# A change to a kernel

A Trainium2 kernel in Tile. Each change is traced through the code before it is run; then its result is given, and at the end why.

## The inputs

From the reference program:

~~~python
kernel_name = 'mk_prb_d1_jaxref_r4_7dc0e7'
~~~

The reference program's inputs, by name, type and shape:

~~~text
L0_attn_inputs_q: float32 [1, 4096, 256]
L0_attn_wq: float32 [256, 256]
L0_attn_bq: float32 [256]
L0_attn_aq: float32 [1]
L0_attn_wk: float32 [256, 256]
L0_attn_bk: float32 [256]
L0_attn_ak: float32 [1]
L0_attn_wv: float32 [256, 256]
L0_attn_bv: float32 [256]
L0_attn_av: float32 [1]
L0_attn_wo: float32 [256, 256]
L0_attn_bo: float32 [256]
L0_ffn_wqkv: float32 [2, 256, 1536]
L0_ffn_q_scale: float32 [2, 64]
L0_ffn_k_scale: float32 [2, 64]
L0_ffn_wo: float32 [2, 512, 256]
L0_ffn_ln_g: float32 [2, 256]
L0_ffn_ln_b: float32 [2, 256]
L0_ffn_w1: float32 [2, 256, 1364]
L0_ffn_b1: float32 [2, 1364]
L0_ffn_w2: float32 [2, 682, 256]
L0_ffn_b2: float32 [2, 256]
~~~

## The kernel

This version passes the check below. Parts that the changes do not touch are left out, as marked.

~~~python
import math
from contextlib import ExitStack
import numpy as np
import concourse.bass as bass
import concourse.tile as tile
from concourse import mybir
from concourse.masks import make_identity
from concourse._compat import with_exitstack
F32 = mybir.dt.float32
BF = mybir.dt.bfloat16
I32 = mybir.dt.int32
AF = mybir.ActivationFunctionType
ALU = mybir.AluOpType
AX = mybir.AxisListType
PSUM = bass.MemoryType.PSUM
DRAM = bass.MemoryType.DRAM
S, D, H, DH = 4096, 256, 16, 16
NT = S // 128
NG = S // 512
EPS = 1e-5
FH, FD, WIN, INNER, HID = 8, 64, 128, 512, 682
DEPTH = 2
GT = 256
NGF = S // GT
BIG = -1.0e30
QPARTS = (0, 0, 1, 1, 0, 2, 1, 2)
KPARTS = (0, 1, 0, 1, 2, 0, 2, 1)
LNC = float(np.log(np.sqrt(np.float32(D)) / np.log(np.float32(1 + D))))
EXPLN = "natural_log_exp_and_others"
LAG = 4
R_BUFS = 6
U_BUFS = 2
PRO_LIVE = 6
FFN_SHARE = 1.03
FFN_PRIO = -130
GELU_PRIO = 100
MAX_PRIO = 200
@with_exitstack
def tile_yat_attention_and_local_ffn(ctx: ExitStack, tc: tile.TileContext, io, out):
    nc = tc.nc
    (x, wq, bq, aq, wk, bk, ak, wv, bv, av, wo, bo, wqkv, q_scale, k_scale, fwo, ln_g, ln_b,
     w1, b1, w2, b2, tables, cpack, lmask, spread) = io
    V, A, G, T = nc.vector, nc.scalar, nc.gpsimd, nc.tensor
    cp = ctx.enter_context(tc.tile_pool(name="const", bufs=1))
    dp = ctx.enter_context(tc.tile_pool(name="dram", bufs=1, space=DRAM))
    ps_s = ctx.enter_context(tc.tile_pool(name="ps_s", bufs=3, space=PSUM))
    ps_v = ctx.enter_context(tc.tile_pool(name="ps_v", bufs=1, space=PSUM))
    ps_f = ctx.enter_context(tc.tile_pool(name="ps_f", bufs=1, space=PSUM))
    hq = ctx.enter_context(tc.tile_pool(name="hq", bufs=2))
    A.preload_act_table_set(EXPLN)
    vh = [hq.tile([128, NT, 17], F32, name=f"vh{i}", bufs=1) for i in range(2)]
    for v_ in vh:
        G.memset(v_[:, :, 16:17], 1.0)
    neg1 = cp.tile([3, 128], BF, name="neg1")
    G.memset(neg1, -1.0)
    pav = ps_v.tile([128, 512], F32, name="pv")
    V.memset(pav, 0.0)
    ident = cp.tile([128, 128], F32, name="ident")
    make_identity(nc, ident)
    consts = cp.tile([128, 32 + 17], F32, name="consts")
    nc.sync.dma_start(consts, cpack)
    blk16 = consts[:, 0:32].rearrange("p (c h) -> p c h", c=2)
    sred = consts[:, 32:49]
    one1 = cp.tile([128, 1], F32, name="one1")
    G.memset(one1, 1.0)
    floor = cp.tile([128, 1], F32, name="floor")
    G.memset(floor, 1.0e-9)
    tiny = cp.tile([128, 1], F32, name="tiny")
    G.memset(tiny, 1.0e-37)
    nhalf = cp.tile([128, NT, H], F32, name="nhalf")
    cneg = cp.tile([128, NT, H], F32, name="cneg")
    q_d = [[dp.tile([3, 128, S], BF, name=f"{m}_d{c}") for c in range(2)] for m in "qk"]
    v_d = dp.tile([S, D], F32, name="v_d")
    xres_d = [[dp.tile([GT, D], F32, name=f"xres{l}_{g}") for g in range(NGF)] for l in range(2)]
    xT_d = [[dp.tile([D, GT], F32, name=f"xT{l}_{g}") for g in range(NGF)] for l in range(2)]
    ff_d = [dp.tile([GT, D], F32, name=f"ff_{g}") for g in range(NGF)]
    o_d = [dp.tile([H, 16, 512], F32, name=f"o_{g}") for g in range(NG)]
    den_d = [dp.tile([H, 512], F32, name=f"den_{g}") for g in range(NG)]
    rec_d = [dp.tile([H, 512], F32, name=f"rec_{g}") for g in range(NG)]
    loaded = {}
    def load_k(h):
        c, r = h // 8, 16 * (h % 8)
        t = hq.tile([128, S], BF, name="K")
        for i, p in enumerate(KPARTS):
            nc.sync.dma_start(t[16 * i:16 * i + 16, :], q_d[1][c][p, r:r + 16, :])
        loaded[h] = t
    def load_v(h):
        nc.sync.dma_start(vh[h % 2][:, :, 0:16], v_d[:, h * 16:h * 16 + 16].rearrange("(t p) d -> p t d", p=128))
    def load_q(h, qb):
        c, r = h // 8, 16 * (h % 8)
        t = hq.tile([128, 512], BF, name="Q")
        for i, p in enumerate(QPARTS):
            nc.sync.dma_start(t[16 * i:16 * i + 16, :], q_d[0][c][p, r:r + 16, qb * 512:(qb + 1) * 512])
        loaded[h, qb] = t
    def exp_exact(t, pool):
        z, n_, p_ = (pool.tile([128, 3], F32, name=f"ex{i}") for i in range(3))
        e_ = pool.tile([128, 3], I32, name="exi")
        V.tensor_scalar(z, t, LNC, None, ALU.mult)
        V.tensor_scalar(n_, z, 1.0 / math.log(2.0), 12582912.0, ALU.mult, ALU.add)
        V.tensor_scalar(n_, n_, 12582912.0, None, ALU.subtract)
        V.scalar_tensor_tensor(z, n_, -0.693359375, z, ALU.mult, ALU.add)
        V.scalar_tensor_tensor(z, n_, 2.12194440e-4, z, ALU.mult, ALU.add)
        V.tensor_scalar(p_, z, 1.0 / 40320, 1.0 / 5040, ALU.mult, ALU.add)
        for d in (720, 120, 24, 6, 2, 1, 1):
            V.tensor_tensor(p_, p_, z, ALU.mult)
            V.tensor_scalar(p_, p_, 1.0 / d, None, ALU.add)
        V.tensor_scalar(e_, n_, 8388608.0, 1065353216.0, ALU.mult, ALU.add)
        V.tensor_tensor(t, p_, e_.bitcast(F32), ALU.mult)
    with tc.tile_pool(name="pro", bufs=1) as pp, tc.tile_pool(name="pro2", bufs=2) as p2, \
            tc.tile_pool(name="pro3", bufs=PRO_LIVE) as p3:
        X = pp.tile([128, NT, D], F32, name="X")
        xv = x.rearrange("o (t p) c -> p (o t) c", p=128)
        for i in range(NG):
            nc.sync.dma_start(X[:, 4 * i:4 * i + 4], xv[:, 4 * i:4 * i + 4])
        W, bs, sc, nsc, wn = {}, {}, {}, {}, {}
        scs = pp.tile([128, 3], F32, name="scs")
        nscs = pp.tile([128, 3], F32, name="nscs")
        for nm, w, a in (("k", wk, ak), ("q", wq, aq), ("v", wv, av)):
            W[nm] = pp.tile([128, 2, D], F32, name=f"w{nm}")
            nc.scalar.dma_start(W[nm], w.rearrange("(k p) n -> p k n", p=128))
            sc[nm] = scs[:, "kqv".index(nm):"kqv".index(nm) + 1]
            nc.scalar.dma_start(sc[nm], a.rearrange("(o n) -> o n", o=1).broadcast_to([128, 1]))
        for nm, b in (("k", bk), ("q", bq)):
            bs[nm] = pp.tile([128, 2], F32, name=f"b{nm}")
            nc.scalar.dma_start(bs[nm], b.rearrange("(c p) -> p c", p=128))
        bs["v"] = pp.tile([128, D], F32, name="bv")
        nc.scalar.dma_start(bs["v"], bv.rearrange("(o n) -> o n", o=1).broadcast_to([128, D]))
        ones = pp.tile([128, 128], F32, name="ones")
        G.memset(ones, 1.0)
        st = pp.tile([128, NT, 6], F32, name="st")
        mv = pp.tile([128, NT, 2], F32, name="mv")
        ve = pp.tile([128, NT], F32, name="ve")
        rs = pp.tile([128, NT], F32, name="rs")
        tm = pp.tile([128, NT], F32, name="tm")
        xsq = pp.tile([128, NT], F32, name="xsq")
        ns = {}
        XT = pp.tile([128, 2, S], F32, name="XT")
        XSQ = pp.tile([128, S], F32, name="XSQ")
        normed = set()
        def norm(g):
            ts = slice(4 * g, 4 * g + 4)
            for t in range(4 * g, 4 * g + 4):
                V.bn_stats(st[:, t, :], X[:, t, :])
                V.bn_aggr(mv[:, t, :], st[:, t, :])
            V.tensor_scalar(ve[:, ts], mv[:, ts, 1], EPS, None, ALU.add)
            A.activation(rs[:, ts], ve[:, ts], AF.Ln)
            A.activation(rs[:, ts], rs[:, ts], AF.Exp, scale=-0.5)
            yield
            V.tensor_tensor(tm[:, ts], rs[:, ts], rs[:, ts], ALU.mult)
            V.tensor_tensor(tm[:, ts], tm[:, ts], ve[:, ts], ALU.mult)
            V.tensor_scalar(tm[:, ts], tm[:, ts], -0.5, 1.5, ALU.mult, ALU.add)
            V.tensor_tensor(rs[:, ts], rs[:, ts], tm[:, ts], ALU.mult)
            V.tensor_tensor(tm[:, ts], rs[:, ts], rs[:, ts], ALU.mult)
            V.scalar_tensor_tensor(xsq[:, ts], mv[:, ts, 1], float(D), tm[:, ts], ALU.mult, ALU.mult)
            V.tensor_scalar(xsq[:, ts], xsq[:, ts], EPS, None, ALU.add)
            for t in range(4 * g, 4 * g + 4):
                V.tensor_scalar(X[:, t, :], X[:, t, :], mv[:, t, 0:1], rs[:, t:t + 1], ALU.subtract, ALU.mult)
            pt = ps_s.tile([128, 2, 512], F32, name="pt")
            for t in range(4):
                for c in range(2):
                    T.transpose(pt[:, c, t * 128:(t + 1) * 128], X[:, 4 * g + t, c * 128:(c + 1) * 128], ident)
            yield
            gs = slice(g * 512, (g + 1) * 512)
            A.copy(XT[:, :, gs], pt)
            for z in range(2):
                f = 2 * g + z
# ... lines 167 to 169 left out
            pt = ps_s.tile([128, 512], F32, name="pt")
            for t in range(4):
                T.matmul(pt[:, t * 128:(t + 1) * 128], lhsT=xsq[:, 4 * g + t:4 * g + t + 1].broadcast_to([128, 128]),
                         rhs=ident, start=True, stop=True)
            A.copy(XSQ[:, gs], pt)
            normed.add(g)
        def neg_recip(t):
            e = p3.tile([128, 2, 512], F32, name="e", bufs=3)
            A.activation(e, t, AF.Ln, bias=floor)
            A.activation(e, e, AF.Exp, scale=-1.0)
            yield
            V.tensor_tensor(t, t, e, ALU.mult)
            V.scalar_tensor_tensor(t, t, 2.0, e, ALU.subtract, ALU.mult)
        def yat_qk(nm, g):
            m = "qk".index(nm)
            gs = slice(g * 512, (g + 1) * 512)
            ps = ps_s.tile([128, 2, 512], F32, name="pt")
            for c in range(2):
                for k in range(2):
                    T.matmul(ps[:, c], lhsT=W[nm][:, k, c * 128:(c + 1) * 128], rhs=XT[:, k, gs],
                             start=k == 0, stop=k == 1)
            yield
            y = p3.tile([128, 2, 512], F32, name="y")
            A.activation(y, ps, AF.Square)
            t = p3.tile([128, 2, 512], F32, name="yt")
            V.scalar_tensor_tensor(t, ps, -2.0, XSQ[:, gs].unsqueeze(1).broadcast_to([128, 2, 512]), ALU.mult, ALU.add)
            yield
            for c in range(2):
                A.activation(t[:, c], t[:, c], AF.Relu, bias=wn[nm][:, c:c + 1])
            yield from neg_recip(t)
            V.tensor_tensor(y, y, t, ALU.mult)
            yield
            for c in range(2):
                A.activation(y[:, c], y[:, c], AF.Identity, bias=bs[nm][:, c:c + 1], scale=nsc[nm])
            pb = p2.tile([128, 2, 3, 512], BF, name="pb")
            V.tensor_copy(pb[:, :, 0], y)
            V.tensor_tensor(t, y, pb[:, :, 0], ALU.subtract)
            yield
            A.copy(pb[:, :, 1], t)
            V.tensor_tensor(pb[:, :, 2], t, pb[:, :, 1], ALU.subtract)
            for c in range(2):
                nc.sync.dma_start(q_d[m][c].rearrange("s p n -> p s n")[:, :, gs], pb[:, c])
            A.activation(y, y, AF.Square)
            yield
            pn = ps_f.tile([H, 512], F32, name="pf")
            for c in range(2):
                T.matmul(pn, lhsT=blk16[:, c], rhs=y[:, c], start=c == 0, stop=c == 1)
            yield
            if nm == "k":
                ns[g] = p2.tile([H, 512], F32, name="ns", bufs=3)
                A.copy(ns[g], pn)
                if g == NG - 1:
                    load_q(0, 0)
                    load_k(0)
                return
            V.tensor_tensor(ns[g], ns[g], pn, ALU.add)
            yield
            pn = ps_f.tile([128, 4, H], F32, name="pf")
            for j in range(4):
                T.transpose(pn[:, j], ns[g][:, j * 128:(j + 1) * 128], ident[0:H, 0:H])
            yield
            V.tensor_scalar(nhalf[:, 4 * g:4 * g + 4], pn, 0.5, None, ALU.mult)
            V.tensor_scalar(cneg[:, 4 * g:4 * g + 4], pn, EPS, -0.25, ALU.add, ALU.mult)
        def yat_v(g):
            ps = ps_s.tile([128, 4, D], F32, name="pt")
            for j in range(4):
                for k in range(2):
                    T.matmul(ps[:, j], lhsT=XT[:, k, (4 * g + j) * 128:(4 * g + j + 1) * 128], rhs=W["v"][:, k],
                             start=k == 0, stop=k == 1)
            yield
            y = p3.tile([128, 4, D], F32, name="y")
            A.activation(y, ps, AF.Square)
            t = p3.tile([128, 4, D], F32, name="yt")
            V.scalar_tensor_tensor(t, ps, -2.0, wn["v"].unsqueeze(1).broadcast_to([128, 4, D]), ALU.mult, ALU.add)
            yield
            for j in range(4):
                A.activation(t[:, j], t[:, j], AF.Relu, bias=xsq[:, 4 * g + j:4 * g + j + 1])
            yield from neg_recip(t.rearrange("p t d -> p (t d)").rearrange("p (a b) -> p a b", a=2))
            V.tensor_tensor(y, y, t, ALU.mult)
            V.scalar_tensor_tensor(y, y, nsc["v"], bs["v"].unsqueeze(1).broadcast_to([128, 4, D]), ALU.mult, ALU.add)
            nc.sync.dma_start(v_d[g * 512:(g + 1) * 512, :].rearrange("(t p) d -> p t d", p=128), y)
        first = norm(0)
        next(first)
        next(first)
        for nm in "kqv":
            sqw = p2.tile([128, 2, D], F32, name="sqw")
            A.activation(sqw, W[nm], AF.Square)
            pt = ps_s.tile([128, D], F32, name="pt")
            if nm == "v":
                wn[nm] = pp.tile([128, D], F32, name="wnv")
                for k in range(2):
                    T.matmul(pt, lhsT=ones, rhs=sqw[:, k], start=k == 0, stop=k == 1)
                A.copy(wn[nm], pt)
            else:
                wn[nm] = pp.tile([128, 2], F32, name=f"wn{nm}")
                for c in range(2):
                    for k in range(2):
                        T.matmul(pt[:, c:c + 1], lhsT=sqw[:, k, c * 128:(c + 1) * 128], rhs=ones[:, 0:1],
                                 start=k == 0, stop=k == 1)
                V.tensor_copy(wn[nm], pt[:, 0:2])
        exp_exact(scs, pp)
        V.tensor_scalar(nscs, scs, -1.0, None, ALU.mult)
        for i, nm in enumerate("kqv"):
            V.tensor_scalar(bs[nm], bs[nm], sc[nm], None, ALU.mult)
            nsc[nm] = nscs[:, i:i + 1]
        todo = [(None, first), (None, norm(1))]
        todo += [(0, yat_qk("k", 0))]
        for g in range(NG):
            if g + 2 < NG:
                todo.append((None, norm(g + 2)))
            if g + 1 < NG:
                todo.append((g + 1, yat_qk("k", g + 1)))
            todo += [(g, yat_qk("q", g)), (g, yat_v(g))]
        live = []
        while todo or live:
            while todo and len(live) < PRO_LIVE:
                live.append(todo.pop(0))
            for it in list(live):
                if it[0] is not None and it[0] not in normed:
                    continue
                try:
# ... lines 291 to 293 left out
    hr = ctx.enter_context(tc.tile_pool(name="hr", bufs=R_BUFS))
    hu = ctx.enter_context(tc.tile_pool(name="hu", bufs=U_BUFS))
    hp = ctx.enter_context(tc.tile_pool(name="hp", bufs=2))
    fw = ctx.enter_context(tc.tile_pool(name="fw", bufs=1))
    fa = ctx.enter_context(tc.tile_pool(name="fa", bufs=1))
    fb = ctx.enter_context(tc.tile_pool(name="fb", bufs=2))
    msk = fw.tile([128, 2, 256], F32, name="msk")
    nc.sync.dma_start(msk, lmask.rearrange("b p n -> p b n"))
    kT = fa.tile([128, 4, 3, 128], F32, name="kT")
    va = fa.tile([128, 3, INNER], F32, name="va")
    ut = fw.tile([64, 512], F32, name="ut")
    G.memset(ut, 1.0)
    def ffn():
        for l in range(DEPTH):
            wqkv_s = fw.tile([128, 2, 3 * INNER], F32, name="wqkv_s")
            nc.sync.dma_start(wqkv_s, wqkv[l].rearrange("(k p) n -> p k n", p=128))
            fwo_s = fw.tile([128, 4, D], F32, name="fwo_s")
            nc.sync.dma_start(fwo_s, fwo[l].rearrange("(k p) n -> p k n", p=128))
            w1_s = fw.tile([128, 2, 2 * HID], F32, name="w1_s")
            nc.sync.dma_start(w1_s, w1[l].rearrange("(k p) n -> p k n", p=128))
            w2_s = fw.tile([128, 6, D], F32, name="w2_s")
# ... lines 315 to 317 left out
            b1_s = fw.tile([128, 2, 6], F32, name="b1_s")
# ... lines 319 to 323 left out
            lngb = fw.tile([128, 2, 2], F32, name="lngb")
            nc.sync.dma_start(lngb[:, 0], ln_g[l].rearrange("(c p) -> p c", p=128))
            nc.sync.dma_start(lngb[:, 1], ln_b[l].rearrange("(c p) -> p c", p=128))
            scl = fw.tile([128, 4, FD], F32, name="scl")
            for i, s_ in enumerate((q_scale, k_scale)):
                for z in range(2):
                    nc.sync.dma_start(scl[:, 2 * i + z], s_[l:l + 1, :].broadcast_to([128, FD]))
            xlast = None
            G.memset(kT[:, :, 2], 0.0)
            G.memset(va[:, 2], 0.0)
            def fetch(g):
                hT = fa.tile([128, 2, GT], F32, name="hT")
                nc.sync.dma_start(hT[:, 0], xT_d[l][g][0:128, :])
                nc.sync.dma_start(hT[:, 1, 1:GT], xT_d[l][g][128:256, 0:GT - 1])
                if g:
                    nc.sync.dma_start(hT[:, 1, 0:1], xT_d[l][g - 1][128:256, GT - 1:GT])
                else:
                    G.memset(hT[:, 1, 0:1], 0.0)
                tab = fa.tile([128, 2, 4, FD], F32, name="tab")
                nc.sync.dma_start(tab, tables[g * GT:(g + 1) * GT].rearrange("(t p) f d -> p t f d", p=128))
                return hT, tab
            def rotated(src, tb, qr):
                s3 = src.rearrange("p (h d) -> p h d", h=FH)
                for z in range(2):
                    o, w = (0, 9) if z == 0 else (32, 8)
                    dst = qr[:, o:o + 128 * w].rearrange("p (f h d) -> p f h d", f=2, d=FD)[:, :, 0:FH, 0:32]
                    V.tensor_tensor(dst, s3[:, :, 32 * z:32 * z + 32].unsqueeze(1).broadcast_to([128, 2, FH, 32]),
                                    tb[:, :, 32 * z:32 * z + 32].unsqueeze(2).broadcast_to([128, 2, FH, 32]), ALU.mult)
            def turned(qr, dst):
                pt = ps_f.tile([128, 4, 128], F32, name="pf")
                for c in range(4):
                    for f in range(2):
                        o = 544 * f + c * 128
                        T.matmul(pt[:, c], lhsT=qr[:, o:o + 128], rhs=ident, is_transpose=True, start=f == 0, stop=f == 1)
                A.copy(dst, pt)
            nxt = fetch(0)
            for g in range(NGF):
                hT, tab = nxt
                xres = fa.tile([128, 2, D], F32, name="xres")
# ... lines 363 to 365 left out
                qT = fa.tile([128, 4, GT], F32, name="qT")
                rn = fb.tile([128, 2, 2, FH], F32, name="rn")
                for i in (1, 0):
                    for b in range(2):
                        slot = (2 * g + b) % 3
                        pq = ps_f.tile([128, INNER], F32, name="pf")
# ... lines 372 to 374 left out
                        sq = fa.tile([128, INNER], F32, name="fsq")
                        A.activation(sq, pq, AF.Square)
                        qr = fb.tile([128, 1152], F32, name="qr")
                        if i == 0:
                            rotated(pq, tab[:, b, 0:2], qr)
                        V.tensor_reduce(rn[:, i, b], sq.rearrange("p (h d) -> p h d", h=FH), AX.X, ALU.add)
                        if i == 1:
                            A.activation(rn[:, 1, b], rn[:, 1, b], AF.Ln, bias=tiny)
# ... lines 383 to 397 left out
                for b in range(2):
                    pv = ps_f.tile([128, INNER], F32, name="pf")
# ... lines 400 to 406 left out
                if g % 2 == 0:
                    xm = fa.tile([128, 4, D], F32, name="xm")
                oT = qT
                def looked(c):
                    P = fb.tile([128, 2, 2, 256], F32, name="P")
                    mx = fb.tile([128, 4], F32, name="mx")
                    for e in range(2):
                        r = 64 * e
                        pss = ps_f.tile([128, 2, 256], F32, name="pf")
# ... lines 416 to 431 left out
                    m3 = fb.tile([128, 3, 4], BF, name="fm3")
                    md = fb.tile([128, 4], F32, name="fmd")
# ... lines 434 to 437 left out
                    mT = fb.tile([3, 128, 4], BF, name="qr")
# ... lines 439 to 441 left out
                def summed(c):
                    P, mT = held.pop(c)
                    pT = []
                    for e in range(2):
                        pp_ = ps_f.tile([128, 4, 128], F32, name="pf")
# ... lines 447 to 452 left out
                        pT.append(fb.tile([128, 4, 128], F32, name="pT"))
                        A.activation(pT[e], pp_, AF.Exp, scale=-1.0)
                        yield 480, 0, 640
                    po = ps_f.tile([128, 2, GT], F32, name="pf")
                    for z in (1, 0):
                        for i, (j0, j1) in enumerate(((1, 3), (0, 1), (3, 4))):
                            for e in range(2):
                                lv = one1.broadcast_to([128, 64]) if z else \
                                    va[:, (2 * g + (0, -1, 1)[i]) % 3, (2 * c + e) * 64:(2 * c + e + 1) * 64]
                                o0 = 128 * (i == 2)
                                T.matmul(po[64 * e:64 * e + 64, z, o0:o0 + 128 * (j1 - j0)], lhsT=lv,
                                         rhs=pT[e][:, j0:j1].rearrange("p j n -> p (j n)"), start=i == 0, stop=i == 2)
                        if z:
                            inv = fa.tile([128, GT], F32, name="fsq")
                            A.activation(inv, po[:, 1], AF.Ln)
                            A.activation(inv, inv, AF.Exp, scale=-1.0)
                    V.tensor_tensor(oT[:, c], po[:, 0], inv, ALU.mult)
                    yield 570, 330, 1500
# ... lines 471 to 476 left out
                pw = ps_f.tile([128, 2, D], F32, name="pf")
                for b in range(2):
                    for c in range(4):
                        T.matmul(pw[:, b], lhsT=oT[:, c, b * 128:(b + 1) * 128], rhs=fwo_s[:, c], start=c == 0, stop=c == 3)
                    if b == 0:
                        yield 0, 0, 1720
                V.tensor_tensor(xm[:, 2 * (g % 2):2 * (g % 2) + 2], pw, xres, ALU.add)
                yield 0, 600, 1720
                if g % 2 == 0:
                    continue
                xh = fa.tile([128, 4, D], F32, name="gg")
                nc.sync.dma_start(xh[:, :, 0:128], xm[:, :, 0:128])
                nc.sync.dma_start(xh[1:128, :, 128:256], xm[0:127, :, 128:256])
                nc.sync.dma_start(xh[0:1, 1:4, 128:256], xm[127:128, 0:3, 128:256])
                if xlast is not None:
                    nc.sync.dma_start(xh[0:1, 0, 128:256], xlast)
                else:
                    G.memset(xh[0:1, 0, 128:256], 0.0)
                xlast = fa.tile([1, 128], F32, name="xlast")
                nc.sync.dma_start(xlast, xm[127:128, 3, 128:256])
                yield 0, 0, 0
                st = fa.tile([128, 4, 6], F32, name="fst")
                mv = fa.tile([128, 4, 2], F32, name="fmv")
# ... lines 500 to 502 left out
                rstd = fa.tile([128, 4], F32, name="frs")
                V.tensor_scalar(rstd, mv[:, :, 1], EPS, None, ALU.add)
                A.activation(rstd, rstd, AF.Ln)
                A.activation(rstd, rstd, AF.Exp, scale=-0.5)
                yield 200, 1800, 0
                hn = fa.tile([128, 4, D], F32, name="qT")
                for t in range(4):
                    V.tensor_scalar(hn[:, t], xh[:, t], mv[:, t, 0:1], rstd[:, t:t + 1], ALU.subtract, ALU.mult)
                yield 0, 1100, 0
                h2 = fa.tile([128, 2, 512], F32, name="h2")
                for c in range(2):
                    ph = ps_f.tile([128, 512], F32, name="pf")
                    for t in range(4):
                        T.transpose(ph[:, t * 128:(t + 1) * 128], hn[:, t, c * 128:(c + 1) * 128], ident)
                    V.tensor_scalar(h2[:, c], ph, lngb[:, 0, c:c + 1], lngb[:, 1, c:c + 1], ALU.mult, ALU.add)
                    yield 0, 650, 430
                gg = fa.tile([128, 6, 512], F32, name="gg")
                def up(s_, m):
                    mw = 128 if m < 5 else 42
                    pm = ps_f.tile([128, 512], F32, name="pf")
                    for k in range(2):
                        T.matmul(pm[0:mw], lhsT=w1_s[:, k, s_ * HID + m * 128:s_ * HID + m * 128 + mw],
                                 rhs=h2[:, k], start=k == 0, stop=k == 1)
                    return mw, pm
                for m in (5, 0, 1, 2, 3, 4):
                    mw, pm = up(1, m)
                    V.tensor_scalar(gg[0:mw, m], pm[0:mw], b1_s[0:mw, 1, m:m + 1], None, ALU.add)
                    yield 0, 650, 1720
                with tc.high_priority(offset=GELU_PRIO):
# ... lines 532 to 537 left out
                for m in range(6):
                    mw, pm = up(0, m)
                    dst = gg[:, m] if m < 5 else ut[0:42]
                    V.scalar_tensor_tensor(dst, pm[0:mw], b1_s[0:mw, 0, m:m + 1], gg[0:mw, m], ALU.add, ALU.mult)
                    yield 0, 650, 1720
                xo = fa.tile([128, 4, D], F32, name="qT")
                for z in range(2):
                    pw = ps_f.tile([128, 2, D], F32, name="pf")
                    for j in range(2):
                        t = 2 * z + j
                        for m in range(5):
                            T.matmul(pw[:, j], lhsT=gg[:, m, t * 128:(t + 1) * 128], rhs=w2_s[:, m], start=m == 0, stop=False)
                        T.matmul(pw[:, j], lhsT=ut[0:43, t * 128:(t + 1) * 128], rhs=w2_s[0:43, 5], start=False, stop=True)
                        if j == 0:
                            yield 0, 0, 2580
                    V.tensor_tensor(xo[:, 2 * z:2 * z + 2], pw, xm[:, 2 * z:2 * z + 2], ALU.add)
                    yield 0, 600, 2580
                if l < DEPTH - 1:
                    xoT = fa.tile([128, 2, 512], F32, name="h2")
                    for c in range(2):
                        ph = ps_f.tile([128, 512], F32, name="pf")
                        for t in range(4):
                            T.transpose(ph[:, t * 128:(t + 1) * 128], xo[:, t, c * 128:(c + 1) * 128], ident)
                        V.tensor_copy(xoT[:, c], ph)
                        yield 0, 600, 430
# ... lines 563 to 566 left out
                else:
                    for z in range(2):
                        xres = fa.tile([128, 2, D], F32, name="xres")
                        f = g - 1 + z
                        nc.sync.dma_start(xres, x[0, f * GT:(f + 1) * GT].rearrange("(t p) c -> p t c", p=128))
                        V.tensor_tensor(xo[:, 2 * z:2 * z + 2], xo[:, 2 * z:2 * z + 2], xres, ALU.add)
                        nc.sync.dma_start(ff_d[f].rearrange("(t p) c -> p t c", p=128), xo[:, 2 * z:2 * z + 2])
                    yield 0, 1200, 0
    tiles = [(h, qt) for h in range(H) for qt in range(NT)]
    quads = [(h, qb) for h in range(H) for qb in range(NT // 4)]
    state = {}
    load_v(0)
    mode = {}
    load = [0.0, 0.0]
    def paired(n):
        if n not in mode:
            mode[n] = load[0] > load[1]
            load[0] += 5400 if mode[n] else 7200
            load[1] += 6230 if mode[n] else 4660
        return mode[n]
    def scores(n):
        i, half = divmod(n, 2)
        h, qt = tiles[i]
        if half == 0 and qt == 4 and h + 1 < H:
            load_k(h + 1)
            load_v(h + 1)
        if half == 0 and qt % 4 == 0 and i // 4 + 1 < len(quads):
            load_q(*quads[i // 4 + 1])
        if half == 0:
            state[i] = hp.tile([128, 2], F32, name="mm", bufs=4)
        r_ = hr.tile([128, 2048], F32, name="r")
        Q, K = loaded[h, qt // 4], loaded[h]
        for z in range(2):
            if z:
                yield
            o = half * 2048 + z * 1024
            ps = ps_s.tile([128, 1024], F32, name="pt")
            for j in range(2):
                T.matmul(ps[:, j * 512:(j + 1) * 512], lhsT=Q[:, (qt % 4) * 128:(qt % 4 + 1) * 128],
                         rhs=K[:, o + j * 512:o + (j + 1) * 512], start=True, stop=True)
            A.activation(r_[:, z * 1024:z * 1024 + 1024], ps, AF.Square)
        V.tensor_scalar(r_, r_, nhalf[:, qt, h:h + 1], 0.5 * EPS, ALU.subtract, ALU.subtract)
        u = hu.tile([128, 2048], F32, name="u")
        state[i, half] = r_, u
        if paired(n):
            V.tensor_tensor(u[:, 0:1024], r_[:, 0:1024], r_[:, 1024:2048], ALU.mult)
    def positive(n):
        i, half = divmod(n, 2)
        r_, u = state[i, half]
        if paired(n):
            V.tensor_scalar(u[:, 1024:2048].bitcast(I32), u[:, 0:1024].bitcast(I32), 0x7FFFFFFF, None, ALU.bitwise_and)
        else:
            V.tensor_scalar(u.bitcast(I32), r_.bitcast(I32), 0x7FFFFFFF, None, ALU.bitwise_and)
    def recip(n):
        i, half = divmod(n, 2)
        h, qt = tiles[i]
        mm = state[i]
        r_, u = state[i, half]
        if paired(n):
            z = u[:, 1024:2048]
            A.activation(z, z, AF.Ln)
            A.activation(z, z, AF.Exp, scale=-2.0)
            V.scalar_tensor_tensor(z, z, cneg[:, qt, h:h + 1], u[:, 0:1024], ALU.mult, ALU.mult)
            scale = 1.0
            rv = r_.rearrange("p (s n) -> p s n", s=2)
            zv = z.unsqueeze(1).broadcast_to([128, 2, 1024])
        else:
            A.activation(u, u, AF.Ln)
            A.activation(u, u, AF.Exp, scale=-2.0)
            rv, zv, scale = r_, u, cneg[:, qt, h:h + 1]
        with tc.high_priority(offset=MAX_PRIO):
            V.tensor_tensor_reduce(rv, rv, zv, scale, mm[:, 0:1] if half else -3.0e38, ALU.mult, ALU.max,
                                   mm[:, half:half + 1])
            if half:
                m3 = hp.tile([128, 3], BF, name="m3")
                G.tensor_copy(m3[:, 0:1], mm[:, 1:2])
                G.tensor_tensor(m3[:, 1:2], mm[:, 1:2], m3[:, 0:1], ALU.subtract)
                md = hp.tile([128, 1], F32, name="md")
                G.tensor_tensor(md, mm[:, 1:2], m3[:, 0:1], ALU.subtract)
                G.tensor_tensor(m3[:, 2:3], md, m3[:, 1:2], ALU.subtract)
                mT = hp.tile([3, 128], BF, name="mT", bufs=3)
                for c_ in range(3):
                    nc.sync.dma_start(mT[c_:c_ + 1, :], m3[:, c_:c_ + 1])
                state[i, "m"] = mT
    def soft(i, half):
        h, qt = tiles[i]
        n = 2 * i + half
        r_ = state.pop((i, half))[0]
        swap = paired(n)
        for z in range(2):
            pt = ps_s.tile([128, 1024], F32, name="pt")
            for b in range(2):
                o = 1024 * z + 512 * b
                T.matmul(pt[:, 512 * b:512 * b + 512].rearrange("p (s n) -> p s n", s=4), lhsT=neg1,
                         rhs=state[i, "m"].unsqueeze(1).broadcast_to([3, 4, 128]), start=True, stop=False)
                for j in range(4):
                    T.matmul(pt[:, 512 * b + j * 128:512 * b + (j + 1) * 128], lhsT=r_[:, o + j * 128:o + (j + 1) * 128],
                             rhs=ident, is_transpose=True, start=False, stop=j == 3)
            pe = hp.tile([128, 1024], F32, name="pe", bufs=2)
            A.activation(pe, pt, AF.Exp)
            yield
            flush()
            pend.append((i, half, z, swap, pe))
        if half == 1:
            state.pop(i)
    pend = []
    def flush():
        while pend:
            i, half, z, swap, pe = pend.pop()
            h, qt = tiles[i]
            for j in range(8):
                kt = half * 16 + ((1 - z) if swap else z) * 8 + j
                first = half == 0 and z == 0 and j < 4
                last = half == 1 and z == 1 and j >= 4
                T.matmul(pav[32 * (j % 4):32 * (j % 4) + 17, (qt % 4) * 128:(qt % 4) * 128 + 128], lhsT=vh[h % 2][:, kt, :],
                         rhs=pe[:, j * 128:(j + 1) * 128], start=first, stop=last)
            if half == 1 and z == 1:
                row_done(h, qt)
    def row_done(h, qt):
        if qt % 4 != 3:
            return
        ob = hp.tile([128, 512], F32, name="ob", bufs=1)
        A.copy(ob, pav)
        if (h, qt) == tiles[-1]:
            last_rows(ob)
            return
        pr = ps_f.tile([17, 512], F32, name="pf")
        T.matmul(pr, lhsT=sred, rhs=ob, start=True, stop=True)
        orow = hp.tile([17, 512], F32, name="ob", bufs=1)
        A.copy(orow, pr)
        nc.sync.dma_start(o_d[qt // 4][h], orow[0:16])
        nc.sync.dma_start(den_d[qt // 4][h:h + 1, :], orow[16:17])
        if h == H - 1:
            if qt < NT - 1:
                finals.append(final(qt // 4))
            if qt == NT - 9:
                finals.append(final(NG - 1))
    pace = [0.0]
    def cost(a_, d_, p_):
        return p_ + 0.1 * (a_ + d_)
    fsteps = {(680, 700, 1720): 4, (0, 1900, 0): 4, (480, 0, 860): 8, (680, 2000, 1720): 4, (0, 600, 1720): 6,
              (0, 690, 860): 16, (480, 0, 640): 16, (0, 600, 430): 1, (570, 330, 1500): 8, (0, 0, 1720): 2,
# ... lines 709 to 713 left out
    def fstep():
        if not fdone[0]:
            try:
                with tc.high_priority(offset=FFN_PRIO):
                    a_, d_, p_ = next(ff)
                load[0] += a_
                load[1] += d_
                pace[0] -= cost(a_, d_, p_)
            except StopIteration:
                fdone[0] = True
    late = {}
    def late_load():
        late["wo"] = fw.tile([128, 2, D], F32, name="fwo_s")
        nc.sync.dma_start(late["wo"], wo.rearrange("(k p) n -> p k n", p=128))
        late["bo"] = fw.tile([1, D], F32, name="w2_s")
        nc.sync.dma_start(late["bo"], bo.rearrange("(o n) -> o n", o=1))
        late["spread"] = fw.tile([H, 2, 128], F32, name="wqkv_s")
        nc.sync.dma_start(late["spread"], spread.rearrange("h (c p) -> h c p", c=2))
        late["wo_last"] = fw.tile([16, D], F32, name="scl")
        nc.sync.dma_start(late["wo_last"], wo[D - 16:D, :])
        late["one"] = fw.tile([1, 128], F32, name="w1_s")
        G.memset(late["one"], 1.0)
    ov = out.rearrange("o (t p) c -> p (o t) c", p=128)
    finals = []
    def final(g):
        if not late:
            late_load()
        nh = H if g < NG - 1 else H - 1
        hw = 16 * (nh - 8)
        dn = fb.tile([128, 64], F32, name="pT")
        nc.sync.dma_start(dn[0:8 * nh], den_d[g][0:nh].rearrange("h (a n) -> (h a) n", a=8))
        on = fa.tile([128, 2, 512], F32, name="h2")
        nc.sync.dma_start(on[:, 0], o_d[g][0:8].rearrange("h d n -> (h d) n"))
        nc.sync.dma_start(on[0:hw, 1], o_d[g][8:nh].rearrange("h d n -> (h d) n"))
        fin = fa.tile([128, 4, D], F32, name="qT" if g < NG - 1 else "xm")
# ... lines 749 to 752 left out
        de = fa.tile([H, 512], F32, name="gg")
        nc.sync.dma_start(de[0:nh], rec_d[g][0:nh])
        yield
        for c, w in enumerate((128, hw)):
            pd = ps_f.tile([128, 512], F32, name="pf")
            T.matmul(pd[0:w], lhsT=late["spread"][0:nh, c, 0:w], rhs=de[0:nh], start=True, stop=True)
            V.tensor_tensor(on[0:w, c], on[0:w, c], pd[0:w], ALU.mult)
            yield
        for t2 in range(2):
            pw = ps_f.tile([128, 2, D], F32, name="pf")
            for t in range(2):
                for c, w in enumerate((128, hw)):
                    T.matmul(pw[:, t], lhsT=on[0:w, c, (2 * t2 + t) * 128:(2 * t2 + t + 1) * 128],
                             rhs=late["wo"][0:w, c], start=c == 0, stop=False)
                T.matmul(pw[:, t], lhsT=late["one"], rhs=late["bo"], start=False, stop=True)
            V.tensor_tensor(fin[:, 2 * t2:2 * t2 + 2], fin[:, 2 * t2:2 * t2 + 2], pw, ALU.add)
            yield
        if g < NG - 1:
            nc.sync.dma_start(ov[:, 4 * g:4 * g + 4], fin)
        else:
            late["fin"] = fin
    def last_rows(ob):
# ... lines 775 to 777 left out
        pr = ps_s.tile([128, 1024], F32, name="pt")
        for z, lv in ((1, sred[:, 16:17].broadcast_to([128, 16])), (0, sred[:, 0:16])):
            T.matmul(pr[0:16, 512 * z:512 * z + 512], lhsT=lv, rhs=ob, start=True, stop=True)
        iv = fa.tile([16, 512], F32, name="h2")
        V.reciprocal(iv, pr[0:16, 512:1024])
        on = fa.tile([16, 512], F32, name="gg")
        V.tensor_tensor(on, pr[0:16, 0:512], iv, ALU.mult)
        pw = ps_s.tile([128, 4, D], F32, name="pt")
        for t2 in range(2):
            for t in (2 * t2, 2 * t2 + 1):
                T.matmul(pw[:, t], lhsT=on[:, t * 128:(t + 1) * 128], rhs=late["wo_last"], start=True, stop=True)
            V.tensor_tensor(fin[:, 2 * t2:2 * t2 + 2], fin[:, 2 * t2:2 * t2 + 2], pw[:, 2 * t2:2 * t2 + 2], ALU.add)
            nc.sync.dma_start(ov[:, NT - 4 + 2 * t2:NT - 2 + 2 * t2], fin[:, 2 * t2:2 * t2 + 2])
    def step():
        if not fdone[0]:
            pace[0] += share
            while pace[0] > 0.0 and not fdone[0]:
                fstep()
        elif finals:
            try:
                next(finals[0])
            except StopIteration:
                finals.pop(0)
    NS = 2 * len(tiles)
# ... lines 802 to 823 left out
    half = np.arange(0, FD, 2, dtype=f)
# ... lines 825 to 838 left out
    blk16 = np.concatenate([p[:, None] // 16 + 8 * c == np.arange(16)[None, :] for c in range(2)], 1)
# ... lines 840 to 844 left out
    spread = np.ascontiguousarray(blk16.reshape(128, 2, 16).transpose(2, 1, 0).reshape(16, 256)).astype(f)
    return {"tables": tables, "cpack": cpack, "lmask": lmask, "spread": spread}
_INS = ["L0_attn_inputs_q", "L0_attn_wq", "L0_attn_bq", "L0_attn_aq", "L0_attn_wk", "L0_attn_bk", "L0_attn_ak",
        "L0_attn_wv", "L0_attn_bv", "L0_attn_av", "L0_attn_wo", "L0_attn_bo", "L0_ffn_wqkv", "L0_ffn_q_scale",
        "L0_ffn_k_scale", "L0_ffn_wo", "L0_ffn_ln_g", "L0_ffn_ln_b", "L0_ffn_w1", "L0_ffn_b1", "L0_ffn_w2", "L0_ffn_b2"]
_OUTS = [((1, S, D), "float32")]
def kernel(**inputs):
# ... lines 852 to 859 left out
    for name, a in given:
        arrays[f"in_{name}_dram"] = a
        args.append(nc.dram_tensor(f"in_{name}_dram", a.shape, _mybir.dt.from_np(a.dtype), kind="ExternalInput").ap())
    outs = []
    for i, (shape, dtype) in enumerate(_OUTS):
        dt = _mybir.dt.from_np(_np.dtype(dtype))
        outs.append(nc.dram_tensor(f"out_{i}_dram", shape, dt, kind="ExternalOutput").ap())
# ... lines 867 to 872 left out
~~~

## The check

Each version is built for the chip and then run in the instruction-level simulator with its race detector on. The run must end, and the outputs must be finite and agree with the reference within bounds. A version can fail by a data race, a semaphore race, a deadlock, NaN or inf, wrong values, a read of memory that it has not written, or a refusal by the build. The simulator fills memory that was never written with NaN and refuses most reads of bytes that still belong to an earlier tile. Tile gives a tile its slot at its first write; tiles of one tag take their slots in the order in which the code first writes them, while other ready work may be reordered; a deadlock over slots is found when the kernel is built. The race detector takes semaphore waits and drains, with what follows from them, as order. Queue order serves between TensorE's matmuls and transposes, except in the row-tile case below; on another engine it does not order a compute instruction's write after an earlier compute instruction's read, whatever the distance. It also counts as data races, when nothing orders them, two engines on one PSUM bank and 32-partition quadrant, reads included; two matmuls from different row tiles of one tiling mode into one bank and quadrant; and two Pool instructions in which different Q7 cores both read or both write the same 16 partitions, the cores being counted from each operand's start partition. A wait on an engine's compute instruction covers its earlier compute instructions. Most reads of SBUF or PSUM bytes last written under another tensor's name are refused, padding included.

## Change 1, to the kernel above

~~~diff
--- before.py
+++ after.py
@@ -67,8 +67,6 @@
     G.memset(floor, 1.0e-9)
     tiny = cp.tile([128, 1], F32, name="tiny")
     G.memset(tiny, 1.0e-37)
-    nhalf = cp.tile([128, NT, H], F32, name="nhalf")
-    cneg = cp.tile([128, NT, H], F32, name="cneg")
     q_d = [[dp.tile([3, 128, S], BF, name=f"{m}_d{c}") for c in range(2)] for m in "qk"]
     v_d = dp.tile([S, D], F32, name="v_d")
     xres_d = [[dp.tile([GT, D], F32, name=f"xres{l}_{g}") for g in range(NGF)] for l in range(2)]
@@ -127,6 +125,8 @@
         nc.scalar.dma_start(bs["v"], bv.rearrange("(o n) -> o n", o=1).broadcast_to([128, D]))
         ones = pp.tile([128, 128], F32, name="ones")
         G.memset(ones, 1.0)
+        spr = pp.tile([H, 2, 128], F32, name="spr")
+        nc.sync.dma_start(spr, spread.rearrange("h (c p) -> h c p", c=2))
         st = pp.tile([128, NT, 6], F32, name="st")
         mv = pp.tile([128, NT, 2], F32, name="mv")
         ve = pp.tile([128, NT], F32, name="ve")
@@ -201,6 +201,42 @@
             yield
             for c in range(2):
                 A.activation(y[:, c], y[:, c], AF.Identity, bias=bs[nm][:, c:c + 1], scale=nsc[nm])
+            A.activation(t, y, AF.Square)
+            yield
+            pn = ps_f.tile([H, 512], F32, name="pf")
+            for c in range(2):
+                T.matmul(pn, lhsT=blk16[:, c], rhs=t[:, c], start=c == 0, stop=c == 1)
+            yield
+            if nm == "k":
+                ns[g] = p2.tile([H, 512], F32, name="ns", bufs=3)
+                A.copy(ns[g], pn)
+            else:
+                V.tensor_tensor(ns[g], ns[g], pn, ALU.add)
+                yield
+                pn = ps_f.tile([128, 4, H], F32, name="pf")
+                for j in range(4):
+                    T.transpose(pn[:, j], ns[g][:, j * 128:(j + 1) * 128], ident[0:H, 0:H])
+                nn, z, w = (p2.tile([128, 4, H], F32, name=f"nn{i}") for i in range(3))
+                V.tensor_scalar(nn, pn, 0.5, 0.5 * EPS, ALU.mult, ALU.add)
+                A.activation(z, nn, AF.Ln)
+                A.activation(z, z, AF.Exp, scale=-0.5)
+                yield
+                V.tensor_tensor(w, z, z, ALU.mult)
+                V.tensor_tensor(w, w, nn, ALU.mult)
+                V.tensor_scalar(w, w, -0.5, 1.5, ALU.mult, ALU.add)
+                V.tensor_tensor(z, z, w, ALU.mult)
+                pn = ps_f.tile([H, 512], F32, name="pf")
+                for j in range(4):
+                    T.transpose(pn[:, j * 128:(j + 1) * 128], z[:, j], ident)
+                yield
+                zs = p2.tile([H, 512], F32, name="zs")
+                A.copy(zs, pn)
+                yield
+                ps = ps_s.tile([128, 2, 512], F32, name="pt")
+                for c in range(2):
+                    T.matmul(ps[:, c], lhsT=spr[:, c], rhs=zs, start=True, stop=True)
+                yield
+                V.tensor_tensor(y, y, ps, ALU.mult)
             pb = p2.tile([128, 2, 3, 512], BF, name="pb")
             V.tensor_copy(pb[:, :, 0], y)
             V.tensor_tensor(t, y, pb[:, :, 0], ALU.subtract)
@@ -209,27 +245,9 @@
             V.tensor_tensor(pb[:, :, 2], t, pb[:, :, 1], ALU.subtract)
             for c in range(2):
                 nc.sync.dma_start(q_d[m][c].rearrange("s p n -> p s n")[:, :, gs], pb[:, c])
-            A.activation(y, y, AF.Square)
-            yield
-            pn = ps_f.tile([H, 512], F32, name="pf")
-            for c in range(2):
-                T.matmul(pn, lhsT=blk16[:, c], rhs=y[:, c], start=c == 0, stop=c == 1)
-            yield
-            if nm == "k":
-                ns[g] = p2.tile([H, 512], F32, name="ns", bufs=3)
-                A.copy(ns[g], pn)
-                if g == NG - 1:
-                    load_q(0, 0)
-                    load_k(0)
-                return
-            V.tensor_tensor(ns[g], ns[g], pn, ALU.add)
-            yield
-            pn = ps_f.tile([128, 4, H], F32, name="pf")
-            for j in range(4):
-                T.transpose(pn[:, j], ns[g][:, j * 128:(j + 1) * 128], ident[0:H, 0:H])
-            yield
-            V.tensor_scalar(nhalf[:, 4 * g:4 * g + 4], pn, 0.5, None, ALU.mult)
-            V.tensor_scalar(cneg[:, 4 * g:4 * g + 4], pn, EPS, -0.25, ALU.add, ALU.mult)
+            if nm == "k" and g == NG - 1:
+                load_q(0, 0)
+                load_k(0)
         def yat_v(g):
             ps = ps_s.tile([128, 4, D], F32, name="pt")
             for j in range(4):
@@ -605,7 +623,7 @@
                 T.matmul(ps[:, j * 512:(j + 1) * 512], lhsT=Q[:, (qt % 4) * 128:(qt % 4 + 1) * 128],
                          rhs=K[:, o + j * 512:o + (j + 1) * 512], start=True, stop=True)
             A.activation(r_[:, z * 1024:z * 1024 + 1024], ps, AF.Square)
-        V.tensor_scalar(r_, r_, nhalf[:, qt, h:h + 1], 0.5 * EPS, ALU.subtract, ALU.subtract)
+        V.tensor_scalar(r_, r_, 1.0, None, ALU.subtract)
         u = hu.tile([128, 2048], F32, name="u")
         state[i, half] = r_, u
         if paired(n):
@@ -626,24 +644,24 @@
             z = u[:, 1024:2048]
             A.activation(z, z, AF.Ln)
             A.activation(z, z, AF.Exp, scale=-2.0)
-            V.scalar_tensor_tensor(z, z, cneg[:, qt, h:h + 1], u[:, 0:1024], ALU.mult, ALU.mult)
+            V.scalar_tensor_tensor(z, z, -0.5, u[:, 0:1024], ALU.mult, ALU.mult)
             scale = 1.0
             rv = r_.rearrange("p (s n) -> p s n", s=2)
             zv = z.unsqueeze(1).broadcast_to([128, 2, 1024])
         else:
             A.activation(u, u, AF.Ln)
             A.activation(u, u, AF.Exp, scale=-2.0)
-            rv, zv, scale = r_, u, cneg[:, qt, h:h + 1]
+            rv, zv, scale = r_, u, -0.5
         with tc.high_priority(offset=MAX_PRIO):
-            V.tensor_tensor_reduce(rv, rv, zv, scale, mm[:, 0:1] if half else -3.0e38, ALU.mult, ALU.max,
-                                   mm[:, half:half + 1])
+            V.tensor_tensor_reduce(rv, rv, zv, scale, -3.0e38, ALU.mult, ALU.max, mm[:, half:half + 1])
             if half:
                 m3 = hp.tile([128, 3], BF, name="m3")
-                G.tensor_copy(m3[:, 0:1], mm[:, 1:2])
-                G.tensor_tensor(m3[:, 1:2], mm[:, 1:2], m3[:, 0:1], ALU.subtract)
-                md = hp.tile([128, 1], F32, name="md")
-                G.tensor_tensor(md, mm[:, 1:2], m3[:, 0:1], ALU.subtract)
-                G.tensor_tensor(m3[:, 2:3], md, m3[:, 1:2], ALU.subtract)
+                md = hp.tile([128, 2], F32, name="md")
+                G.tensor_tensor(md[:, 0:1], mm[:, 0:1], mm[:, 1:2], ALU.max)
+                G.tensor_copy(m3[:, 0:1], md[:, 0:1])
+                G.tensor_tensor(m3[:, 1:2], md[:, 0:1], m3[:, 0:1], ALU.subtract)
+                G.tensor_tensor(md[:, 1:2], md[:, 0:1], m3[:, 0:1], ALU.subtract)
+                G.tensor_tensor(m3[:, 2:3], md[:, 1:2], m3[:, 1:2], ALU.subtract)
                 mT = hp.tile([3, 128], BF, name="mT", bufs=3)
                 for c_ in range(3):
                     nc.sync.dma_start(mT[c_:c_ + 1, :], m3[:, c_:c_ + 1])
~~~

### Trace

1. The diff, hunk by hunk.
   - Const pool: `nhalf` and `cneg` go, 2048 bytes per partition each.
   - Prologue: new `spr` [16,2,128] F32, loaded from `spread` on the sync queue.
   - `yat_qk`: the norm block moves ahead of the bf16 split and squares into `t`. For q it forms `nn`, `z = nn^-1/2` and `zs`, spreads them through a `pt` tile and multiplies `y`. New tags are nn0..nn2 and zs (2 slots each), with one more `pf` and one more `pt`. `load_q`/`load_k` move to the generator's end.
   - `scores`: subtracts 1.0 where it subtracted `nhalf`, then `0.5 * EPS`.
   - `recip`: constant -0.5 replaces `cneg`; each half reduces from -3.0e38; Pool joins the two maxima in `md` [128,2].

2. Does the algebra hold? Let n be the summed norms and nn = 0.5n + 0.5·EPS. Before, r = s² - nn and the score was -0.5·nn/r, since `cneg` is -0.25(n+EPS). Now q is multiplied by nn^-1/2, so s'² = s²/nn and r' = s'² - 1. The score -0.5/r' equals -0.5·nn/(s² - nn). In the paired branch z = |r0r1|^-2, then z·(-0.5)·r0r1, and r0 times that gives -0.5/r1. The swapped halves are undone by `swap`, as before. The algebra is the same in exact arithmetic.

3. Does the spread address the right head? `spread` is `blk16` reshaped to (128,2,16) and transposed to (h,c,p), so entry (h,c,p) is 1 where p//16 + 8c = h. `lhsT=spr[:, c]` is [16,128] and `rhs=zs` is [16,512]; the output [128,512] is one bank per c. Row p of chunk c gets `zs[8c + p//16]`, the head of that channel. `T.transpose(pn[:, j*128:...], z[:, j], ident)` turns [128,16] into [16,128]; four fill 512 columns. Shapes agree.

4. Are the operands legal? `V.tensor_tensor(y, y, ps, ALU.mult)` has one PSUM input. `V.tensor_scalar(nn, pn, ...)` reads PSUM and writes SBUF. The Trainium skill's PSUM page forbids Pool any PSUM access; the Pool lines touch only `mm`, `md` and `m3`, all SBUF. All start at partition 0, so core k stays on its own 16 partitions. The max at `md[:, 0:1]` reads both columns of `mm`, written by the two reduces of this row, under the tile's own name.

5. Space in the prologue is near enough to count, with 32-byte padding.
   - Const: 256+512+224+96 = 1088.
   - hq: 2·2176 + 2·8192 + 2·1024 = 22784.
   - pro: X 32768, XT 32768, XSQ 16384, weights 6144, bv and wnv 2048, ones 512, spr 1024, st 768, mv 256, four rows 512, small ones 320: 93504.
   - pro2: sqw 4096, pb 12288, ns 6144, nn0..nn2 1536, zs 4096: 28160.
   - pro3: 24576+24576+12288 = 61440.
   - Sum 206976 against about 212,800, so about 5,900 bytes are left. PSUM stays 6+1+1 banks.

6. Can one `pf` slot lock? For q, the first `pn` is read by the add; the second is written and read in one step; the third is written, then read by `A.copy(zs, pn)` one round later. Another generator's `pf` write falling between waits for that copy. The copy needs only `pn` and a zs slot. A zs is held from that copy to the `spr` matmuls a round later. Successive q generators run the same steps in turn, so when a third q reaches zs the first is past it. The `spr` matmuls need a `pt`; in q its reader, the multiply into `y`, allocates nothing. The readers of the first `ps` in `yat_qk` and of the `ps` in `yat_v` allocate `y`/`yt`, with six slots for at most six live generators. No circle appears.

7. Is `ns[g]` written before q adds to it? Live starts as first, norm(1), k0, norm(2), k1, q0. k0 and q0 both wait on `normed` 0 and take the same number of yields to the norm; k0 runs first in each round. `ns` has 3 slots, and k3 is queued after q0, which frees its `ns` at the four transposes. Is the moved load early? k7 emits its own DMA before `load_q(0, 0)` and `load_k(0)`, and q0 was queued several groups earlier, so Tile records the DRAM write before each read.

8. Does reusing `t` harm anything? It is dead after `y = y*t`; the square is read by the `blk16` matmuls, and `t = y - pb` overwrites it later with a tracked dependency. `y` is scaled before `pb`, so q_d holds the scaled q.

9. Precision of z: `z` comes from Ln and Exp. The ScalarE page of the Trainium skill gives exp errors up to 165 ULP, about 1e-5; one Newton step squares that to about 1e-10, leaving a few fp32 roundings. These enter s'² at roughly 1e-7 to 3e-7, comparable with the former rounding of s² against `nhalf`.

10. What happens where r' is zero? Before, s² - nhalf came first; near cancellation it is exact and a multiple of the ulp of its operands. Then float(5e-6) was subtracted. With nhalf of order 1 the grid is about 6e-8 to 1.2e-7, on which float(5e-6), with bits far finer, does not lie. So r was effectively never exactly 0.

11. Now EPS is rounded into `nn`, and `V.tensor_scalar(r_, r_, 1.0, None, ALU.subtract)` yields exactly 0 whenever the PSUM score is exactly ±1.0 (its fp32 neighbours square to other values). Then `positive` gives 0, Ln(0) is -inf, and `Exp` with scale -2.0 gives +inf; the ScalarE page has special results for ±0 and infinities. The reduce forms 0·inf = NaN in `rv`. In the paired branch u = 0·r1 = 0, and z·u is inf·0 = NaN for both members. Nothing clamps it: `A.activation(u, u, AF.Ln)` has no `floor` bias. `soft` transposes NaN, exponentiates it, and it reaches numerator and denominator.

12. How often can that happen? The pairs number 16·4096·4096 ≈ 2.7e8. A score rounds to 1.0 in a window about 9e-8 wide. With a density of |s'| near 1 of 0.1 to 0.3, 2 to 7 hits are expected; with all |s'| well below 1, none. The drawn values are not printed. The three-part bf16 maximum fits very large scores, meaning r' near 0, since one part serves maxima up to about 1e4; the exact `exp_exact` and three-part q and k also fit a kernel working near cancellation. This is an inference, as `looked` also carries such a split.

13. Weighing: layout, slots, order and algebra close. The open fault is the lost offset that kept the denominator off zero. If scores straddle the pole, NaN in an output is expected before any tolerance question; extra rounding near the pole is a lesser risk. If scores stay small, the version passes, the riskiest access being the third `pf` tile, closed by `A.copy(zs, pn)`. The forecast leans to NaN, with a large remainder for a pass.

Verdict before the run: it produces NaN or inf (chance of passing: 45 in 100).

### Result

The version was refused by the build.

~~~text
AssertionError: tensor_tensor on nc.gpsimd: max with in0 dt.float32, in1 dt.float32 and out dt.float32 has no Pool-engine datapath: with a floating-point out the Pool engine runs only pow, or add, subtract and mult on floating-point inputs (neuron-cc: NCC_IBIR766 "the Pool engine only supports pow/add/subtract/mult for float TensorTensor", or NCC_IXCG966 / NCC_IXCG083 when in0 is a 32- or 64-bit integer); use nc.vector.tensor_tensor
  line 886, in kernel: tile_yat_attention_and_local_ffn(tc, args, outs[0])
  line 836, in tile_yat_attention_and_local_ffn: recip(n)
  line 660, in recip: G.tensor_tensor(md[:, 0:1], mm[:, 0:1], mm[:, 1:2], ALU.max)
~~~

## Trying a fix

The build refuses a `tensor_tensor` `max` issued by `nc.gpsimd`: both inputs and the output are float32, and for a floating-point output Pool's `tensor_tensor` runs only `pow`, `add`, `subtract` and `mult`. Line 660, in `recip`, is `G.tensor_tensor(md[:, 0:1], mm[:, 0:1], mm[:, 1:2], ALU.max)`; 836 and 886 are its callers. The change added it because each half now reduces from -3.0e38, so the row maximum must be joined from both columns of `mm`. Step 4 cleared Pool by memory and partitions, not by operation. The other printed Pool `tensor_tensor` calls are subtractions, which the message allows. A repair can join the two columns on an engine whose `tensor_tensor` has a float `max`, before `m3` is formed. Moving this one line to Vector does so and keeps both independent reductions, where seeding the second half from `mm[:, 0:1]` again would undo part of the change.

~~~diff
--- before.py
+++ after.py
@@ -658,5 +658,5 @@
                 m3 = hp.tile([128, 3], BF, name="m3")
                 md = hp.tile([128, 2], F32, name="md")
-                G.tensor_tensor(md[:, 0:1], mm[:, 0:1], mm[:, 1:2], ALU.max)
+                V.tensor_tensor(md[:, 0:1], mm[:, 0:1], mm[:, 1:2], ALU.max)
                 G.tensor_copy(m3[:, 0:1], md[:, 0:1])
                 G.tensor_tensor(m3[:, 1:2], md[:, 0:1], m3[:, 0:1], ALU.subtract)
~~~

Vector supports this `max`, and Tile orders it after both reductions and before the Pool reads of `md`. No tile, tag or size changes, so the space total stays. The refusal came while the code was being written out, so slot scheduling and all numbers are still untested. The main hidden risk is step 11: a score of exactly ±1.0 makes `r_` zero and the product NaN. The printed inputs do not settle that, so the odds are near even. Chance of passing: 50 in 100.

The patched version produced NaN or inf.

~~~text
NonfiniteError: dt.float32@u_35511_set+1024:[[2048, 128], [1, 1024]]_acted has 1 nonfinite elements, 0.000762939453125%
~~~

### A second try, on top of the first

The first fault is gone: the build accepts the Vector `max`, and one that it hid now shows, the one of step 11. The message names `u` from column 1024 on, 1024 wide, after an activation, with 1 non-finite element, which is 1 of 128·1024. That is the paired branch's `z`, holding `Ln` or `Exp` of `|r0·r1|`. Its product is 0 when a PSUM score is exactly ±1.0: the square is 1.0, and `V.tensor_scalar(r_, r_, 1.0, None, ALU.subtract)` gives 0, so `Ln` gives -inf. The change set this off by dropping the second subtraction, whose `0.5 * EPS` lay off the rounding grid. A repair has to keep `r_` itself off zero. A bias on `Ln` would not serve the member that shares a zero product, since `z·u·r_` would still be 0.

~~~diff
--- before.py
+++ after.py
@@ -624,5 +624,5 @@
                          rhs=K[:, o + j * 512:o + (j + 1) * 512], start=True, stop=True)
             A.activation(r_[:, z * 1024:z * 1024 + 1024], ps, AF.Square)
-        V.tensor_scalar(r_, r_, 1.0, None, ALU.subtract)
+        V.tensor_scalar(r_, r_, 1.0, 1.0e-9, ALU.subtract, ALU.subtract)
         u = hu.tile([128, 2048], F32, name="u")
         state[i, half] = r_, u
~~~

Near 1 the squares step by at least 6e-8, so subtracting 1.0e-9 leaves no zero. Two such values multiply to 1e-18, whose inverse square, 1e36, still fits fp32; their scores reach 5e8, which three bf16 parts hold. EPS stays in `nn`, so the offset adds a negligible bias. The risk left is the pole: rounding decides the sign of a denominator there, and a wrong sign moves all of a row's weight, which may exceed the bounds. Chance of passing: 54 in 100.

The patched version passed the check.

The run confirms that both faults are gone within the check's bounds; the patched version was not run on a chip. Each hunk is supported by its own run: the Vector `max` let the build finish, and the offset removed the non-finite element. The patch cures both. It gives up the Pool engine for the join of the maxima and the bare subtraction of 1.0. The offset also covers the unpaired branch. The sign next to the pole was judged only through the outputs.

## Why change 1 failed

Two rules decide the case. The first comes from the build: Pool has a short list of floating-point `tensor_tensor` operations, and `max` is not on it. Before the change the maximum was taken on VectorE, in `V.tensor_tensor_reduce` seeded with `mm[:, 0:1] if half else -3.0e38`, and Pool only copied and subtracted.

The second is arithmetic: a value that goes through Ln and an inverse power must be kept off zero by the code. Before the change `nhalf` and then `0.5 * EPS` were subtracted, and that last term protected these lines.

On a chip. The build refuses this version, so no program exists and nothing reaches a chip.

The trace in hindsight. Step 4 went wrong. It asked whether the Pool operands were legal and closed on memory and partitions: "all SBUF. All start at partition 0". It did not ask whether Pool has the operation `ALU.max` for F32 in a `tensor_tensor`. In the printed kernel, the Pool calls on this path are `tensor_copy` and `tensor_tensor` with `ALU.subtract`; max appears there only on `V`. A new opcode on a new engine should have been an open question. The engine selection table of the Trainium skill's GPSIMD page sends elementwise "add/mul/max" to VectorE, which was a reason to look; the refusal itself comes from the build's rules.

Steps 10 and 11 hold. They made the lost offset the leading fault, and once the build accepted the kernel the run stopped on a non-finite value in `u`. Step 12 left open whether scores reach ±1.0 on the drawn inputs. The run settles that they do, and with the `1.0e-9` offset, the one difference between the last two runs, the patched version passes. The verdict of NaN thus named a real fault, but the build's refusal hid it.

To carry over. When a change moves an operation to Pool, check the operation together with the instruction form and dtypes, not only memory and partitions: a float `tensor_tensor` there is refused for max, while VectorE takes it. When a change folds an epsilon into a normalised term, check that the denominator can no longer round to exactly zero; a refusal by the build can hide that second fault.
